# Chunked Mamba layer with FP4-quantised MLP, attention and low-rank linear blocks

A Trainium2 kernel in raw Bass, and a series of changes to it. Each change is traced through the code, then its result is given.

The sequence is cut into 16 chunks of 128 tokens, and every engine walks the same periods, -1 to 17, each of 16 slots. In period c the engines scan chunk c state by state, prepare chunk c + 1 and finish the later layers of chunks c - 1 and c - 2. For each of the 16 states PE broadcasts a row of B and a row of C into one of three `bc_ps` banks, ACT makes the decay, Pool makes the drive, the DVE scans and multiplies by C, and PE sums the result into `y_ps`. The buffers `decay` (four), `drive` (two), `dt` and `wx` (two each) rotate, and dense results pass through three PSUM banks. Order between engines in these periods comes from counting semaphores, whose thresholds `value(chunk, name, k)` computes from a fixed number of increments per chunk.

## The inputs

The reference program's inputs, by name, type and shape:

~~~text
L0_attn_x: float32 [2, 2048, 256]
L0_attn_ln1_g: float32 [256]
L0_attn_ln1_b: float32 [256]
L0_attn_in_proj_w: float32 [256, 1024]
L0_attn_conv_w: float32 [512, 1, 4]
L0_attn_conv_b: float32 [512]
L0_attn_x_proj_w: float32 [512, 48]
L0_attn_dt_proj_w: float32 [16, 512]
L0_attn_dt_proj_b: float32 [512]
L0_attn_A_log: float32 [512, 16]
L0_attn_D: float32 [512]
L0_attn_out_proj_w: float32 [512, 256]
L0_attn_ln2_g: float32 [256]
L0_attn_ln2_b: float32 [256]
L0_attn_ffn_w1: float32 [256, 1024]
L0_attn_ffn_b1: float32 [1024]
L0_attn_ffn_w2: float32 [1024, 256]
L0_attn_ffn_b2: float32 [256]
L0_ffn_w_gate: float32 [704, 256]
L0_ffn_w_up: float32 [704, 256]
L0_ffn_w_down: float32 [256, 704]
L1_attn_in_proj_weight: float32 [768, 256]
L1_attn_in_proj_bias: float32 [768]
L1_attn_out_proj_weight: float32 [256, 256]
L1_attn_out_proj_bias: float32 [256]
L1_ffn_qweights: int32 [6, 256, 256]
L1_ffn_scales: float32 [6, 256, 16]
L1_ffn_biases: float32 [6, 256]
L1_ffn_lora_a: float32 [6, 32, 256]
L1_ffn_lora_b: float32 [6, 256, 32]
L1_ffn_ln_gamma: float32 [3, 256]
L1_ffn_ln_beta: float32 [3, 256]
~~~

## The kernel

This version passes the check below. Parts that the changes do not touch are left out, as marked.

~~~python
from contextlib import ExitStack
import numpy as np
import concourse.bass as bass
from concourse import mybir
from concourse.alu_op_type import AluOpType as ALU
F32 = mybir.dt.float32
F32R = mybir.dt.float32r
I32 = mybir.dt.int32
ACT = mybir.ActivationFunctionType
AX = mybir.AxisListType
P = 128
B, L, D = 2, 2048, 256
TC = 128
NC = L // TC
TOK = B * TC
DI, NS, RK, NTAP = 512, 16, 16, 4
DG = DI // P
KD = D // P
FF = 1024
FG = FF // P
IQ = 704
IH = IQ // 2
IK = -(-IQ // P)
IL = IQ - (IK - 1) * P
QB = 16
GR = 88
NGP = IQ // GR
NH, HD = 16, 16
QKV = 3 * D
NLIN, LR = 6, 32
NROW = NLIN // 2
EPS = 1e-5
SEG = TC + 1
XW = NTAP - 1 + TC
MAGIC = 1.5 * 2 ** 22
NUDGE = float(1 - 2.0 ** -24)
USES = {
# ... lines 38 to 47 left out
OWN = {"A": -1, "B": -1, "C": -2, "M": 0, "F": 1}
NBANK = 3
NSPREAD = 3
PE_SLOT = {
# ... lines 52 to 68 left out
PERIODS = range(-1, NC + 2)
def there(chunk):
    return 0 <= chunk < NC
def place_of(group, name):
    names = [n for n, _ in USES[group]]
    at = names.index(name)
    who = USES[group][at][1]
    return at + 1, who, sum(w == who for _, w in USES[group][:at + 1])
def count(group, who=None):
    return sum(who is None or w == who for _, w in USES[group])
ORDER = [(_c + OWN[_g], _g, _n) for _c in PERIODS for _s in range(NS) for _g, _n in PE_SLOT.get(_s, [])
         if there(_c + OWN[_g])]
BANK = {_key: _k % NBANK for _k, _key in enumerate(ORDER)}
EARLIER = {_key: ORDER[_k - NBANK] for _k, _key in enumerate(ORDER) if _k >= NBANK}
PER = dict(
    f_stats=4, f_small=10, f_norm=4, u_saved=1, xp_split=1,
    sp_act=2, sp_pool=2, dtw_ready=3, conv_done=3 * DG, xc_ready=2,
    s_bias=1, h_bias=3,
    bc_spread=NS, bc_sbuf=NS, decay_ready=NS, drive_ready=2 * NS, scan_done=NS, hc_done=NS,
    carry_saved=NS, y_summed=NS + 1,
    yg_ready=2, quant_dve=24, quant_pool=6, s0_ready=1, x1_ready=1,
    op_stats=5, x1_stats=5, b0_stats=5, b1_stats=5, b2_stats=5,
    op_rstd=1, x1_rstd=1, b0_rstd=1, b1_rstd=1, b2_rstd=1, xht_ready=1, h_ready=1,
    kv_diff=2, attn_dve=12, attn_exp=2, gate_ready=1, final_ready=2, stored=16,
    x_loaded=16, x_again=16,
)
for _g in USES:
    PER["pe_" + _g] = count(_g)
    PER["act_" + _g] = count(_g, "act")
    PER["dve_" + _g] = count(_g, "dve")
def value(chunk, name, k):
    return (chunk + 1) * PER[name] + k
def program(nc, x, ln1_g, ln1_b, in_proj_w, conv_w, conv_b, x_proj_w, dt_proj_w, dt_proj_b, A_log, Dskip,
# ... lines 102 to 104 left out
    with ctx:
        def sb(name, shape, dt=F32, stack=ctx):
            return stack.enter_context(nc.sbuf_tensor(name, shape, dt))
        def sem(name):
            return ctx.enter_context(nc.semaphore(name))
# ... lines 110 to 130 left out
        dsk = sb("dsk", [P, DG])
        bf1 = sb("bf1", [P, FG])
        g1c, b1c = sb("g1c", [P, KD]), sb("b1c", [P, KD])
        g2c, b2c = sb("g2c", [P, KD]), sb("b2c", [P, KD])
        lgc, lbc = sb("lgc", [P, 3, KD]), sb("lbc", [P, 3, KD])
        aneg = sb("aneg", [P, DG, NS])
        ident = sb("ident", [P, P])
        pick = sb("pick", [64, 2 * NS], F32R)
        mhalf, epsc, mone = (sb(n, [P, 2]) for n in ("mhalf", "epsc", "mone"))
        zero8 = sb("zero8", [P, DG * B])
        y_ps = [ctx.enter_context(nc.psum_tensor(f"y_ps{j}", [P, DI], F32)) for j in range(2)]
        bc_ps = [ctx.enter_context(nc.psum_tensor(f"bc_ps{k}", [P, 2, TOK], F32)) for k in range(NSPREAD)]
        bank = [ctx.enter_context(nc.psum_tensor(f"bank{k}", [P, 512], F32)) for k in range(NBANK)]
        S = {name: sem(name) for name in PER}
        c_load, c_done, c_prep, c_pe, c_ev, c_pool = (
            sem(n) for n in ("const_loaded", "const_ready", "prep_dve", "prep_pe", "prep_evac", "prep_pool"))
        p_act = sem("prep_act")
        def fp4_dve_scale(v, src, rows, nb, amax, scl, rcp, done, wait):
            v.tensor_reduce(out=amax, in_=src, op=ALU.max, axis=AX.X, apply_absolute_value=True).then_inc(*done)
            wait()
            v.tensor_scalar(scl, amax, 1.0 / 6.0, 1e-12, ALU.mult, ALU.max).then_inc(*done)
            wait()
            v.reciprocal(rcp, scl).then_inc(*done)
            wait()
            v.tensor_scalar(rcp, rcp, NUDGE, None, ALU.mult).then_inc(*done)
        with ExitStack() as pre:
            gate_raw = sb("gate_raw", [GR, 2, NGP, D], F32, pre)
# ... lines 158 to 230 left out
            with nc.Block() as block:
                @block.sync
                def _(sp):
                    with nc.allow_non_contiguous_dma(reason="vectors laid one element a partition, once"):
                        for dst, src in loads:
                            sp.dma_start(dst, src).then_inc(c_load, 16)
                @block.gpsimd
                def _(pool):
                    nc.gpsimd.memset(ident[:, :], 0.0).then_inc(c_done, 1)
                    nc.gpsimd.memset(mhalf[:, :], -0.5).then_inc(c_done, 1)
                    nc.gpsimd.memset(epsc[:, :], EPS).then_inc(c_done, 1)
                    nc.gpsimd.memset(mone[:, :], -1.0).then_inc(c_done, 1)
                    nc.gpsimd.memset(zero8[:, :], 0.0).then_inc(c_done, 1)
                    pool.wait_ge(c_done, 5)
                    nc.gpsimd.affine_select(out=ident[:, :], in_=ident[:, :], compare_op=ALU.not_equal, fill=1.0,
                                            base=0, pattern=[[-1, P]], channel_multiplier=1).then_inc(c_done, 1)
                    for name in PER:
                        pool.sem_inc(S[name], PER[name])
                    pool.wait_ge(c_load, 16 * n_loads)
                    for n, (src, rows, nb) in enumerate(quants):
                        pool.wait_ge(c_prep, 6 * n + 4)
                        nc.gpsimd.tensor_tensor(src, src, q_rcp[0:rows, 0:nb, None].to_broadcast([rows, nb, QB]),
                                                ALU.mult).then_inc(c_pool, 1)
                        pool.wait_ge(c_ev2, 2 * n + 2)
                        nc.gpsimd.tensor_tensor(src, src, q_scl[0:rows, 0:nb, None].to_broadcast([rows, nb, QB]),
                                                ALU.mult).then_inc(c_pool, 1)
                @block.vector
                def _(dve):
                    v = nc.vector
                    dve.wait_ge(c_load, 16 * n_loads)
                    n_prep = [0]
                    def wait_prep():
                        n_prep[0] += 1
                        dve.wait_ge(c_prep, n_prep[0])
                    for n, (src, rows, nb) in enumerate(quants):
                        if n:
                            dve.wait_ge(c_pool, 2 * n)
                        fp4_dve_scale(v, src, rows, nb, q_amax[0:rows, 0:nb], q_scl[0:rows, 0:nb],
                                      q_rcp[0:rows, 0:nb], (c_prep, 1), wait_prep)
                        n_prep[0] += 1
                        dve.wait_ge(c_pool, 2 * n + 1)
                        m = qt[0:rows, 0, 0:nb * QB].rearrange("p (s b) -> p s b", b=QB)
                        v.tensor_scalar(m.bitcast(I32), src.bitcast(I32), 0x7F800000, None,
                                        ALU.bitwise_and).then_inc(c_prep, 1)
                        wait_prep()
                        v.tensor_scalar(m, m, 1.0, MAGIC, ALU.max, ALU.mult).then_inc(c_prep, 1)
                        wait_prep()
                        v.tensor_tensor(src, src, m, ALU.add).then_inc(c_ev2, 1)
                        dve.wait_ge(c_ev2, 2 * n + 1)
                        v.tensor_tensor(src, src, m, ALU.subtract).then_inc(c_ev2, 1)
                    v.tensor_scalar(l_raw[:, :, :], q_raw[:, :, :, :].rearrange("p i k d -> p (i k) d"),
                                    1.0 / 7.5, -1.0, ALU.mult, ALU.add).then_inc(c_prep, 1)
                    wait_prep()
                    lv = l_raw[:, :, :].rearrange("p i (s b) -> p (i s) b", b=QB)
                    v.tensor_tensor(lv, lv, sc_raw[:, :, :].rearrange("p i s -> p (i s)")[:, :, None]
                                    .to_broadcast([P, NLIN * KD * D // QB, QB]), ALU.mult).then_inc(c_prep, 1)
                    wait_prep()
                    dve.wait_ge(p_act, 1)
                    v.tensor_scalar(aneg[:, :, :], aneg[:, :, :], -1.0, None, ALU.mult).then_inc(c_prep, 1)
                    dve.wait_ge(c_done, 6)
                    v.tensor_copy(pick[0:32, :], ident[0:32, 0:32]).then_inc(c_prep, 1)
                    v.tensor_copy(pick[32:64, :], ident[32:64, 32:64]).then_inc(c_prep, 1)
                    for g in range(DG):
                        v.tensor_scalar(d_diag[:, g, :], ident[:, :], dsk[:, g:g + 1], None, ALU.mult)\
                            .then_inc(c_prep, 1)
                @block.scalar
                def _(act):
                    act.wait_ge(c_load, 16 * n_loads)
                    nc.scalar.activation(aneg[:, :, :], al_raw[:, :, :], ACT.Exp).then_inc(p_act, 1)
                    for n, (dst, parts) in enumerate(turns):
                        act.wait_ge(c_pe, n + 1)
                        rows, cols = parts[0][2], sum(p[1] for p in parts)
                        nc.scalar.activation(dst, bank[n % NBANK][0:rows, 0:cols], ACT.Copy).then_inc(c_ev, 1)
                    for n, (i, k) in enumerate(folds):
                        act.wait_ge(c_pe, n_turns + n + 1)
                        nc.scalar.activation(w_l[:, i, k, :], bank[(n_turns + n) % NBANK][:, 0:D], ACT.Copy)\
                            .then_inc(c_ev, 1)
                @block.tensor
                def _(pe):
                    pe.wait_ge(c_load, 16 * n_loads)
                    pe.wait_ge(c_done, 6)
                    pe.wait_ge(c_pool, 2 * len(quants))
                    for n, (dst, parts) in enumerate(turns):
                        if n >= NBANK:
                            pe.wait_ge(c_ev, n - NBANK + 1)
                        for src, rows, cols, at in parts:
                            last = nc.tensor.transpose(bank[n % NBANK][0:cols, at:at + rows], src,
                                                       ident[0:rows, 0:rows])
                        last.then_inc(c_pe, 1)
                    pe.wait_ge(c_prep, 6 * len(quants) + 2)
                    pe.wait_ge(c_ev, n_turns)
                    for n, (i, k) in enumerate(folds):
                        m = n_turns + n
                        if n >= NBANK:
                            pe.wait_ge(c_ev, m - NBANK + 1)
                        dst = bank[m % NBANK]
                        for j in range(KD):
                            nc.tensor.matmul(dst[:, j * P:(j + 1) * P], l_raw[:, i * KD + j, k * P:(k + 1) * P],
                                             ident[:, :], start=(j == 0), stop=False, skip_group_check=True)
                        nc.tensor.matmul(dst[:, 0:D], la_raw[:, i, k * P:(k + 1) * P], lb_t[:, i, :],
                                         start=False, stop=True, skip_group_check=True).then_inc(c_pe, 1)
# ... lines 332 to 336 left out
        xq_t = sb("xq_t", [P, KD, B, TC])
        sz = [sb(f"sz{p}", [P, B, DI]) for p in range(2)]
        xc = sb("xc", [P, DG, TOK])
        dt = [sb(f"dt{p}", [P, DG, TOK]) for p in range(2)]
        wx = [sb(f"wx{p}", [P, DG, TOK]) for p in range(2)]
        bc = [sb(f"bc{p}", [64, TOK], F32R) for p in range(2)]
        dtl = sb("dtl", [80, TOK])
        decay = [sb(f"decay{k}", [P, DG * B, SEG]) for k in range(4)]
        drive = [sb(f"drive{k}", [P, DG * B, SEG]) for k in range(2)]
        bc_sb = [sb(f"bc_sb{k}", [P, TOK]) for k in range(2)]
        carry = sb("carry", [P, NS, DG * B])
        wide = sb("wide", [P, FG, TOK])
        tmp_l, tmp_u = wide[:, 0:4, :], wide[:, 4:8, :]
        yg_t = wide[:, 0:4, :]
        xht = sb("xht", [P, B, D])
        s0 = sb("s0", [P, B, D])
        s0b = sb("s0b", [P, B, D])
        hb = sb("hb", [P, B, D])
        op_a = sb("op_a", [P, KD, TOK])
# ... lines 356 to 375 left out
        def filled(group, chunk, name):
            return S["pe_" + group], value(chunk, "pe_" + group, place_of(group, name)[0])
        def emptied(group, chunk, name):
            _, who, k = place_of(group, name)
            return S[f"{who}_{group}"], value(chunk, f"{who}_{group}", k)
        def dense(group, chunk, name):
            return bank[BANK[chunk, group, name]]
        def spread(chunk, n):
            return bc_ps[(chunk * NS + n) % NSPREAD]
        def fl(buf):
            return buf[:, :, :].rearrange("p j d -> p (j d)")
        def pe_body(pe, c):
# ... lines 388 to 390 left out
            def bank_free(group, chunk, name):
                g, at, n = (EARLIER[chunk, group, name][k] for k in (1, 0, 2))
                return emptied(g, at, n)
            def turn(dst, pieces, group):
                for n, src in enumerate(pieces):
                    rows = src.shape[1]
                    last = t.transpose(dst[0:rows, n * P:(n + 1) * P], src, ident[:, :])
                last.then_inc(S["pe_" + group], 1)
            def token_blocks(buf):
                return [buf[:, j, k * P:(k + 1) * P] for k in range(KD) for j in range(B)]
            def tokens(dst, lhs, rhs, kp, group, row=None):
                for j in range(B):
                    for k in range(kp):
                        last = t.matmul(dst[:, j * D:(j + 1) * D], lhs(k, j), rhs(k),
                                        start=(k == 0 and j == 0), stop=(row is None and k == kp - 1),
                                        skip_group_check=True)
                if row is not None:
                    last = t.matmul(dst[:, 0:B * D], ident[0:NROW, row:row + 1].to_broadcast([NROW, P]),
                                    b_rows[:, None, :].to_broadcast([NROW, B, D]), start=False, stop=True,
                                    skip_group_check=True)
                last.then_inc(S["pe_" + group], 1)
            def tile_of(buf):
                return lambda k, j: buf[:, k, j * P:(j + 1) * P]
# ... lines 414 to 550 left out
            def sum_y(hc, stop):
                for j in range(B):
                    for g in range(DG):
                        last = t.matmul(y_ps[j][:, g * P:(g + 1) * P], hc[:, g * B + j, 1:SEG], ident[:, :],
                                        start=False, stop=stop, is_transpose=True, skip_group_check=True)
                last.then_inc(S["y_summed"], 1)
            def skip_y():
                for j in range(B):
                    for g in range(DG):
                        last = t.matmul(y_ps[j][:, g * P:(g + 1) * P], xc[:, g, j * P:(j + 1) * P], d_diag[:, g, :],
                                        start=(g == 0), stop=False, skip_group_check=True)
                last.then_inc(S["y_summed"], 1)
            def broadcast(chunk, n):
                at = chunk * NS + n - NSPREAD
                if at >= 0:
                    pe.wait_ge(S["hc_done"], value(at // NS, "hc_done", at % NS + 1))
                dst = spread(chunk, n)
                for k, r in enumerate((n, NS + n)):
                    last = t.matmul(dst[:, k, :], pick[:, r:r + 1].to_broadcast([64, P]), bc[chunk % 2][:, :],
                                    start=(k == 0), stop=True, skip_group_check=True)
                last.then_inc(S["bc_spread"], 1)
            for s in range(NS):
                if tail and s == 0:
                    pe.wait_ge(S["hc_done"], value(tc, "hc_done", NS))
                    sum_y(decay[(NS - 1) % 4], True)
                if scan and s == 1:
# ... lines 577 to 579 left out
                if scan and s:
                    pe.wait_ge(S["hc_done"], value(c, "hc_done", s))
                    sum_y(decay[(s - 1) % 4], False)
                if scan and s + 2 < NS:
# ... lines 584 to 603 left out
        def act_body(act, c):
# ... lines 605 to 607 left out
            def two(dst, src, func, scale, bias, group):
                for k in range(2):
                    last = a_.activation(dst(k), src[:, k * TOK:(k + 1) * TOK], func, scale=scale(k), bias=bias(k))
                last.then_inc(S["act_" + group], 1)
            def copy(dst, src, group):
                a_.activation(dst[:, :, :].rearrange("p a n -> p (a n)"), src[:, :], ACT.Copy).then_inc(S["act_" + group], 1)
            def gelu_block(group, chunk, blk):
                act.wait_ge(*filled(group, chunk, f"b{blk}T"))
                two(lambda k: op_a[:, k, :], dense(group, chunk, f"b{blk}T"), ACT.Gelu, lambda k: lgc[:, blk, k:k + 1],
                    lambda k: lbc[:, blk, k:k + 1], group)
            def norm(dst, src, scale, bias):
                for j in range(B):
                    a_.activation(dst[:, j, :], src[:, j, :], ACT.Identity, scale=f_sm[:, scale, j:j + 1],
                                  bias=f_sm[:, bias, j:j + 1]).then_inc(S["f_norm"], 1)
            def state(chunk, n):
                act.wait_ge(S["bc_spread"], value(chunk, "bc_spread", n + 1))
                act.wait_ge(S["drive_ready"], value(chunk, "drive_ready", 2 * (n - 1)))
                a_.activation(bc_sb[n % 2][:, :], spread(chunk, n)[:, 0, :], ACT.Copy).then_inc(S["bc_sbuf"], 1)
                if n >= 4:
                    act.wait_ge(S["y_summed"], value(chunk, "y_summed", n - 2))
                else:
                    act.wait_ge(S["y_summed"], value(chunk - 1, "y_summed", NS + n - 2))
                for g in range(DG):
                    last = a_.activation(decay[n % 4][:, g * B:(g + 1) * B, 1:SEG],
                                         dt[chunk % 2][:, g, :].rearrange("p (b t) -> p b t", b=B), ACT.Exp,
                                         scale=aneg[:, g, n:n + 1])
                last.then_inc(S["decay_ready"], 1)
            def save_carry(chunk, n):
                act.wait_ge(S["scan_done"], value(chunk, "scan_done", n + 1))
                a_.activation(carry[:, n, :], drive[n % 2][:, :, SEG - 1], ACT.Copy).then_inc(S["carry_saved"], 1)
            for s in range(NS):
                if scan and s + 1 < NS:
                    state(c, s + 1)
                if front and s == NS - 1:
                    act.wait_ge(S["dtw_ready"], value(fc, "dtw_ready", 3))
                    state(fc, 0)
                if scan and s:
# ... lines 645 to 647 left out
                if last_tail:
# ... lines 649 to 652 left out
                    if s == 9:
                        act.wait_ge(*emptied("C", uc, "b2b"))
                        if tail:
                            act.wait_ge(S["x1_ready"], value(tc, "x1_ready", 1))
                        a_.activation(gate[:, :, :], h[p][:, :, :], ACT.Silu).then_inc(S["gate_ready"], 1)
                if scan:
                    if s == 2:
                        act.wait_ge(*filled("M", c, "xqT"))
                        a_.activation(xq_t[:, :, :, :].rearrange("p k b t -> p (k b t)"), dense("M", c, "xqT")[:, :],
                                      ACT.Copy).then_inc(S["act_M"], 1)
                    if s in (3, 4):
                        j = s - 3
# ... lines 665 to 668 left out
                if tail:
                    if s == 1:
                        for m in range(2):
                            act.wait_ge(*filled("A", tc, f"ygT{m}"))
                            a_.activation(yg_t[:, 2 * m:2 * m + 2, :].rearrange("p a n -> p (a n)"),
                                          dense("A", tc, f"ygT{m}")[:, :], ACT.Copy).then_inc(S["act_A"], 1)
                    if s == 4:
                        act.wait_ge(*filled("A", tc, "u2T"))
# ... lines 677 to 700 left out
                if front:
# ... lines 702 to 718 left out
                    if s == 8:
                        for m in range(2):
                            act.wait_ge(*emptied("F", fc, f"xi{2 * m + 1}"))
                            xm = xc[:, 2 * m:2 * m + 2, :].rearrange("p a n -> p (a n)")
                            a_.activation(xm, xm, ACT.Silu).then_inc(S["xc_ready"], 1)
                        for j in range(B):
                            act.wait_ge(*filled("F", fc, f"z{j}"))
# ... lines 726 to 731 left out
                    if s == 9:
                        act.wait_ge(*filled("F", fc, "xp"))
                        b_ = dense("F", fc, "xp")
                        act.wait_ge(S["bc_spread"], value(c - 1, "bc_spread", NS) if c > 0 else 0)
                        a_.activation(bc[q][:, :], b_[0:64, 0:TOK], ACT.Copy)
                        a_.activation(dtl[64:80, :], b_[64:80, 0:TOK], ACT.Copy).then_inc(S["xp_split"], 1)
                if scan and s == 10:
                    for m in range(3):
                        act.wait_ge(*filled("M", c, f"hqT{m}"))
                        b_ = dense("M", c, f"hqT{m}")
                        if m < 2:
                            a_.activation(hq_t[:, 2 * m:2 * m + 2, :].rearrange("p a n -> p (a n)"), b_[:, :],
                                          ACT.Copy).then_inc(S["act_M"], 1)
                        else:
                            a_.activation(hq_t[:, 4, :], b_[:, 0:TOK], ACT.Copy)
                            a_.activation(hq_t[0:IL, 5, :], b_[0:IL, TOK:2 * TOK], ACT.Copy).then_inc(S["act_M"], 1)
                if scan and s == 11:
                    act.wait_ge(*filled("M", c, "dn"))
                    if last_tail:
                        act.wait_ge(S["final_ready"], value(uc, "final_ready", 1))
                    if tail:
                        act.wait_ge(S["x1_ready"], value(tc, "x1_ready", 1))
                    a_.activation(fl(gate), dense("M", c, "dn")[:, :], ACT.Silu).then_inc(S["act_M"], 1)
                if front and s == 11:
                    if tail:
                        act.wait_ge(*filled("A", tc, "f2"))
                    if there(c - 1):
                        act.wait_ge(S["decay_ready"], value(c - 1, "decay_ready", NS))
                    for m in range(2):
                        act.wait_ge(*filled("F", fc, f"dt{m}"))
                        b_ = dense("F", fc, f"dt{m}")
                        for k in range(2):
                            g = 2 * m + k
                            a_.activation(tmp_l[:, g, :], b_[:, k * TOK:(k + 1) * TOK], ACT.Abs, bias=dtb[:, g:g + 1])
                            last = a_.activation(dt[q][:, g, :], b_[:, k * TOK:(k + 1) * TOK], ACT.Relu,
                                                 bias=dtb[:, g:g + 1])
                        last.then_inc(S["act_F"], 1)
                    act.wait_ge(*emptied("F", fc, "dt1"))
                    if there(c - 1):
                        act.wait_ge(S["drive_ready"], value(c - 1, "drive_ready", 2 * NS))
                    a_.activation(wx[q][:, :, :], tmp_l, ACT.Exp, scale=-1.0).then_inc(S["sp_act"], 1)
                    act.wait_ge(S["sp_act"], value(fc, "sp_act", 1))
                    a_.activation(tmp_l, wx[q][:, :, :], ACT.Ln, bias=1.0).then_inc(S["sp_act"], 1)
        def pool_body(pool, c):
            g_ = nc.gpsimd
            tc, uc, fc, p, q = c - 1, c - 2, c + 1, c % 2, (c + 1) % 2
            scan, tail, front = there(c), there(tc), there(fc)
            def drive_state(chunk, n):
                pool.wait_ge(S["bc_sbuf"], value(chunk, "bc_sbuf", n + 1))
                pool.wait_ge(S["hc_done"], value(chunk, "hc_done", n - 1))
                pool.wait_ge(S["carry_saved"], value(chunk, "carry_saved", n - 1))
                d = drive[n % 2]
                g_.tensor_tensor(d[:, :, 0], carry[:, n, :], zero8[:, :], ALU.add).then_inc(S["drive_ready"], 1)
                g_.tensor_tensor(d[:, :, 1:SEG].rearrange("p (g b) t -> p g b t", b=B),
                                 wx[chunk % 2][:, :, :].rearrange("p g (b t) -> p g b t", b=B),
                                 bc_sb[n % 2][:, :].rearrange("p (b t) -> p b t", b=B)[:, None, :, :]
                                 .to_broadcast([P, DG, B, TC]), ALU.mult).then_inc(S["drive_ready"], 1)
            def blocks(buf, n):
                return buf[:, 0:n, None].to_broadcast([P, n, QB])
            def scale_in(chunk, src, dst, nb, dve_at):
                pool.wait_ge(S["quant_dve"], value(chunk, "quant_dve", dve_at))
                g_.tensor_tensor(dst, src, blocks(rcp, nb), ALU.mult).then_inc(S["quant_pool"], 1)
            def scale_out(chunk, src, dst, nb, dve_at):
                pool.wait_ge(S["quant_dve"], value(chunk, "quant_dve", dve_at))
                g_.tensor_tensor(dst, src, blocks(scl, nb), ALU.mult).then_inc(S["quant_pool"], 1)
            def bias_h(chunk, blk):
                g_.tensor_tensor(hb[:, :, :], h[chunk % 2][:, :, :], b_l[:, blk, None, :].to_broadcast([P, B, D]),
                                 ALU.add).then_inc(S["h_bias"], 1)
            def root(name, of, chunk):
                pool.wait_ge(S[of], value(chunk, of, 5))
                g_.tensor_tensor(rstd[:, :], veps[:, :], mhalf[:, :], ALU.pow).then_inc(S[name], 1)
            for s in range(NS):
                if scan and s + 1 < NS:
                    drive_state(c, s + 1)
                if front and s == NS - 1:
                    pool.wait_ge(S["dtw_ready"], value(fc, "dtw_ready", 3))
                    drive_state(fc, 0)
                if scan:
                    if s == 1:
                        qv = q1[:, 0:B * D].rearrange("p (s b) -> p s b", b=QB)
                        scale_out(c, qv, qv, B * D // QB, 8)
                    if s in (5, 7):
                        j = (s - 5) // 2
                        if j == 0:
                            pool.wait_ge(*filled("M", c, "xqT"))
                        scale_in(c, hq[:, j, :].rearrange("p (s b) -> p s b", b=QB),
                                 q1.rearrange("p (s b) -> p s b", b=QB), IQ // QB, 12 + 8 * j)
# ... lines 819 to 822 left out
                if tail and s == 11:
                    pool.wait_ge(*emptied("B", tc, "qkv3"))
                    if scan:
                        pool.wait_ge(*filled("M", c, "hqT2"))
                    for part, dst in ((1, kd_), (2, vd_)):
                        pv = [lin[:, j, :].rearrange("p (h c d) -> p h c d", c=3, d=HD)[:, :, part, :] for j in range(B)]
                        g_.tensor_tensor(dst.rearrange("p (h d) -> p h d", d=HD), pv[0], pv[1],
                                         ALU.subtract).then_inc(S["kv_diff"], 1)
                if front:
                    if s == 3:
                        pool.wait_ge(S["f_stats"], value(fc, "f_stats", 4))
                        pool.wait_ge(S["f_norm"], value(fc - 1, "f_norm", 4))
                        mean, var = f_mv[:, :, 0], f_mv[:, :, 1]
                        r = [f_sm[:, k, :] for k in range(8)]
# ... lines 837 to 848 left out
                        for k, step in enumerate(steps):
                            if k:
                                pool.wait_ge(S["f_small"], value(fc, "f_small", k))
                            step().then_inc(S["f_small"], 1)
                    if s == 12:
                        pool.wait_ge(S["sp_act"], value(fc, "sp_act", 1))
                        g_.tensor_scalar(tmp_u, wx[q][:, :, :], 1.0, -1.0, ALU.add, ALU.add).then_inc(S["sp_pool"], 1)
                        pool.wait_ge(S["sp_pool"], value(fc, "sp_pool", 1))
                        g_.tensor_tensor(tmp_u, wx[q][:, :, :], tmp_u, ALU.subtract).then_inc(S["sp_pool"], 1)
                    if s == 15:
                        if tail:
                            pool.wait_ge(S["attn_dve"], value(tc, "attn_dve", 12))
                        scale_in(fc, xn[q][:, :, :].rearrange("p j (s b) -> p (j s) b", b=QB),
                                 q1[:, 0:B * D].rearrange("p (s b) -> p s b", b=QB), B * D // QB, 4)
                if tail:
                    if s == 2:
                        root("op_rstd", "op_stats", tc)
                        g_.tensor_tensor(s0b[:, :, :], s0[:, :, :], b_f2[:, None, :].to_broadcast([P, B, D]),
                                         ALU.add).then_inc(S["s_bias"], 1)
                    if s == 9:
                        pool.wait_ge(S["h_ready"], value(tc, "h_ready", 1))
                        if there(uc):
                            pool.wait_ge(*emptied("C", uc, "b2b"))
                        bias_h(tc, 0)
                    if s == 14:
                        pool.wait_ge(*emptied("B", tc, "b0b"))
                        bias_h(tc, 1)
                    if s == 7:
                        root("x1_rstd", "x1_stats", tc)
                    if s == 10:
                        root("b0_rstd", "b0_stats", tc)
                    if s == 15:
                        root("b1_rstd", "b1_stats", tc)
                if there(uc) and s == 4:
                    root("b2_rstd", "b2_stats", uc)
                    pool.wait_ge(*emptied("C", uc, "b1b"))
                    bias_h(uc, 2)
        def dve_body(dve, c):
            v = nc.vector
            tc, uc, fc, p, q = c - 1, c - 2, c + 1, c % 2, (c + 1) % 2
            scan, tail, last_tail, front = there(c), there(tc), there(uc), there(fc)
            def scan_state(n):
                dve.wait_ge(S["decay_ready"], value(c, "decay_ready", n + 1))
                dve.wait_ge(S["drive_ready"], value(c, "drive_ready", 2 * n + 2))
                dec, drv = decay[n % 4], drive[n % 2]
                v.tensor_tensor_scan(drv[:, :, :].rearrange("p s t -> p (s t)"), dec[:, :, :].rearrange("p s t -> p (s t)"),
                                     drv[:, :, :].rearrange("p s t -> p (s t)"), 0.0, ALU.mult, ALU.add)\
                    .then_inc(S["scan_done"], 1)
                dve.wait_ge(S["scan_done"], value(c, "scan_done", n + 1))
                dve.wait_ge(S["bc_spread"], value(c, "bc_spread", n + 1))
                v.tensor_tensor(dec[:, :, 1:SEG].rearrange("p (g b) t -> p g b t", b=B),
                                drv[:, :, 1:SEG].rearrange("p (g b) t -> p g b t", b=B),
                                spread(c, n)[:, 1, :].rearrange("p (b t) -> p b t", b=B)[:, None, :, :]
                                .to_broadcast([P, DG, B, TC]), ALU.mult).then_inc(S["hc_done"], 1)
            def stats(src, st, mv, name, chunk):
                for j in range(B):
                    v.bn_stats(st[:, j, :], src[:, j, :]).then_inc(S[name], 1)
                dve.wait_ge(S[name], value(chunk, name, 2))
                for j in range(B):
                    v.bn_aggr(mv[:, j, :], st[:, j, :]).then_inc(S[name], 1)
            def norm_stats(src, name, chunk):
                stats(src, t_st, t_mv, name, chunk)
                dve.wait_ge(S[name], value(chunk, name, 4))
                v.tensor_scalar(veps[:, :], t_mv[:, :, 1], EPS, None, ALU.add).then_inc(S[name], 1)
            def norm_apply(dst, src, name, chunk, done):
                dve.wait_ge(S[name], value(chunk, name, 1))
                for j in range(B):
                    last = v.tensor_scalar(dst[:, j, :], src[:, j, :], t_mv[:, j, 0:1], rstd[:, j:j + 1],
                                           ALU.subtract, ALU.mult)
                last.then_inc(S[done], 1)
            def halves(b_):
                return b_[:, :].rearrange("p (j d) -> p j d", j=B)
            def quant_scale(chunk, src, nb, base):
                n = [base]
                def wait():
                    n[0] += 1
                    dve.wait_ge(S["quant_dve"], value(chunk, "quant_dve", n[0]))
                fp4_dve_scale(v, src, P, nb, amax[:, 0:nb], scl[:, 0:nb], rcp[:, 0:nb], (S["quant_dve"], 1), wait)
            def quant_round(chunk, cols, base, pool_at):
                a, m = q1[:, 0:cols], q2[:, 0:cols]
                dve.wait_ge(S["quant_pool"], value(chunk, "quant_pool", pool_at))
                v.tensor_scalar(m.bitcast(I32), a.bitcast(I32), 0x7F800000, None, ALU.bitwise_and)\
                    .then_inc(S["quant_dve"], 1)
                dve.wait_ge(S["quant_dve"], value(chunk, "quant_dve", base + 1))
                v.tensor_scalar(m, m, 1.0, MAGIC, ALU.max, ALU.mult).then_inc(S["quant_dve"], 1)
                dve.wait_ge(S["quant_dve"], value(chunk, "quant_dve", base + 2))
                v.tensor_tensor(a, a, m, ALU.add).then_inc(S["quant_dve"], 1)
                dve.wait_ge(S["quant_dve"], value(chunk, "quant_dve", base + 3))
                v.tensor_tensor(a, a, m, ALU.subtract).then_inc(S["quant_dve"], 1)
            def head(buf, j, part):
                return buf[:, j, :].rearrange("p (h c d) -> p h c d", c=3, d=HD)[:, :, part, :]
            def up_times_gate(j):
                for half in range(2):
                    dve.wait_ge(*filled("M", c, f"u{j}{half}"))
                    dve.wait_ge(*emptied("M", c, f"g{j}{half}"))
                    hs = hq[:, j, half * IH:(half + 1) * IH]
                    v.tensor_tensor(hs, hs, dense("M", c, f"u{j}{half}")[:, 0:IH], ALU.mult).then_inc(S["dve_M"], 1)
            def add_block(group, chunk, blk):
                name = f"b{blk}b"
                dve.wait_ge(*filled(group, chunk, name))
                dve.wait_ge(S["h_bias"], value(chunk, "h_bias", blk + 1))
                v.tensor_tensor(fl(h[chunk % 2]), dense(group, chunk, name)[:, :], fl(hb), ALU.add)\
                    .then_inc(S["dve_" + group], 1)
# ... lines 952 to 1068 left out
            def front_slot(s):
# ... lines 1070 to 1079 left out
                if s == 13:
                    dve.wait_ge(S["sp_act"], value(fc, "sp_act", 2))
                    v.tensor_tensor(dt[q][:, :, :], dt[q][:, :, :], tmp_l, ALU.add).then_inc(S["dtw_ready"], 1)
                    dve.wait_ge(S["sp_pool"], value(fc, "sp_pool", 2))
                    dve.wait_ge(S["dtw_ready"], value(fc, "dtw_ready", 1))
                    v.tensor_tensor(dt[q][:, :, :], dt[q][:, :, :], tmp_u, ALU.add).then_inc(S["dtw_ready"], 1)
                    dve.wait_ge(S["dtw_ready"], value(fc, "dtw_ready", 2))
                    v.tensor_tensor(wx[q][:, :, :], dt[q][:, :, :], xc[:, :, :], ALU.mult).then_inc(S["dtw_ready"], 1)
                if s == 14:
                    quant_scale(fc, xn[q][:, :, :].rearrange("p j (s b) -> p (j s) b", b=QB), B * D // QB, 0)
# ... lines 1090 to 1132 left out
        with nc.Block() as block:
            @block.sync
            def _(sp):
                for c in PERIODS:
                    sp_body(sp, c)
                sp.wait_ge(S["stored"], value(NC - 1, "stored", 16))
            @block.gpsimd
            def _(pool):
                nc.gpsimd.memset(carry[:, :, :], 0.0).then_inc(c_done, 1)
                nc.gpsimd.memset(u_t[:, :, :, 0:NTAP - 1].rearrange("p k b t -> p (k b) t"), 0.0).then_inc(c_done, 1)
                pool.wait_ge(c_done, 8)
                for c in PERIODS:
                    pool_body(pool, c)
            @block.scalar
            def _(act):
                for c in PERIODS:
                    act_body(act, c)
            @block.tensor
            def _(pe):
                for c in PERIODS:
                    pe_body(pe, c)
            @block.vector
            def _(dve):
                for k in range(4):
                    nc.vector.memset(decay[k][:, :, 0], 0.0).then_inc(c_prep, 1)
                dve.wait_ge(c_prep, 6 * 3 + 5 + DG + 4)
                for c in PERIODS:
                    dve_body(dve, c)
_INS = ['L0_attn_x', 'L0_attn_ln1_g', 'L0_attn_ln1_b', 'L0_attn_in_proj_w', 'L0_attn_conv_w', 'L0_attn_conv_b',
# ... lines 1162 to 1167 left out
def kernel(**inputs):
# ... lines 1169 to 1172 left out
    for name in _INS:
        a = np.ascontiguousarray(inputs[name])
        arrays[f"in_{name}_dram"] = a
        args.append(nc.dram_tensor(f"in_{name}_dram", a.shape, mybir.dt.from_np(a.dtype), kind="ExternalInput").ap())
    o = nc.dram_tensor("out_0_dram", (B, L, D), F32, kind="ExternalOutput").ap()
# ... lines 1178 to 1181 left out
~~~

## The check

Each version is built for the chip and then run in the instruction-level simulator with its race detector on. The run must end, and the outputs must be finite and agree with the reference within bounds. A version can fail by a data race (a PSUM bank conflict among them), a semaphore race, a deadlock, NaN or inf, wrong values, a read of memory that it has not written, or a refusal by the build. The simulator fills memory that was never written with NaN and refuses most reads of bytes that still belong to an earlier tile.

## Change 1, to the kernel above

~~~diff
--- before.py
+++ after.py
@@ -895,7 +895,6 @@
                                      drv[:, :, :].rearrange("p s t -> p (s t)"), 0.0, ALU.mult, ALU.add)\
                     .then_inc(S["scan_done"], 1)
                 dve.wait_ge(S["scan_done"], value(c, "scan_done", n + 1))
-                dve.wait_ge(S["bc_spread"], value(c, "bc_spread", n + 1))
                 v.tensor_tensor(dec[:, :, 1:SEG].rearrange("p (g b) t -> p g b t", b=B),
                                 drv[:, :, 1:SEG].rearrange("p (g b) t -> p g b t", b=B),
                                 spread(c, n)[:, 1, :].rearrange("p (b t) -> p b t", b=B)[:, None, :, :]
@@ -1140,7 +1139,7 @@
             def _(pool):
                 nc.gpsimd.memset(carry[:, :, :], 0.0).then_inc(c_done, 1)
                 nc.gpsimd.memset(u_t[:, :, :, 0:NTAP - 1].rearrange("p k b t -> p (k b) t"), 0.0).then_inc(c_done, 1)
-                pool.wait_ge(c_done, 8)
+                pool.wait_ge(c_done, 7)
                 for c in PERIODS:
                     pool_body(pool, c)
             @block.scalar
~~~

The change drops the DVE's wait on `bc_spread` before the multiply that reads `spread(c, n)[:, 1, :]`, and lowers Pool's last wait on `c_done` from 8 to 7. Two things are to be checked: whether the remaining waits in `scan_state` imply that both matmuls into `spread(c, n)` have finished, and whether every reader of `carry` and `u_t` is still ordered after its memset.

`broadcast` issues two matmuls into `dst[:, k, :]`, and only the second carries `.then_inc(S["bc_spread"], 1)`. The TensorE page of the Trainium skill has matmuls complete in program order, so count n + 1 means that both halves are written. ACT's `state` waits for that count before its copy raises `bc_sbuf`, and Pool's `drive_state` waits for `bc_sbuf` before its second instruction, the product, raises `drive_ready` to 2n + 2. The DVE waits for exactly that value ahead of the scan, so half 1 is written when the multiply reads it.

Five memsets and `affine_select` bring `c_done` to 6; the `carry` memset is the seventh increment and the `u_t` memset the eighth. The Trainium skill's GPSIMD page has each core take instructions in order and an instruction complete when all eight cores are done. Count 7 is therefore the `carry` memset, ahead of the read in `drive_state(0, 0)`. The `u_t` memset stays queued ahead of all of `pool_body`, so every increment by which Pool releases another engine still follows it.

Verdict: it passes the check.

Result: the version passed the check.

## Change 2, on top of change 1

~~~diff
--- before.py
+++ after.py
@@ -84,7 +84,7 @@
     f_stats=4, f_small=10, f_norm=4, u_saved=1, xp_split=1,
     sp_act=2, sp_pool=2, dtw_ready=3, conv_done=3 * DG, xc_ready=2,
     s_bias=1, h_bias=3,
-    bc_spread=NS, bc_sbuf=NS, decay_ready=NS, drive_ready=2 * NS, scan_done=NS, hc_done=NS,
+    bc_spread=NS, decay_ready=NS, drive_ready=NS, carry_in=NS, scan_done=NS, hc_done=NS,
     carry_saved=NS, y_summed=NS + 1,
     yg_ready=2, quant_dve=24, quant_pool=6, s0_ready=1, x1_ready=1,
     op_stats=5, x1_stats=5, b0_stats=5, b1_stats=5, b2_stats=5,
@@ -287,7 +287,7 @@
                     wait_prep()
                     dve.wait_ge(p_act, 1)
                     v.tensor_scalar(aneg[:, :, :], aneg[:, :, :], -1.0, None, ALU.mult).then_inc(c_prep, 1)
-                    dve.wait_ge(c_done, 6)
+                    dve.wait_ge(c_done, 5)
                     v.tensor_copy(pick[0:32, :], ident[0:32, 0:32]).then_inc(c_prep, 1)
                     v.tensor_copy(pick[32:64, :], ident[32:64, 32:64]).then_inc(c_prep, 1)
                     for g in range(DG):
@@ -308,7 +308,7 @@
                 @block.tensor
                 def _(pe):
                     pe.wait_ge(c_load, 16 * n_loads)
-                    pe.wait_ge(c_done, 6)
+                    pe.wait_ge(c_done, 5)
                     pe.wait_ge(c_pool, 2 * len(quants))
                     for n, (dst, parts) in enumerate(turns):
                         if n >= NBANK:
@@ -343,7 +343,6 @@
         dtl = sb("dtl", [80, TOK])
         decay = [sb(f"decay{k}", [P, DG * B, SEG]) for k in range(4)]
         drive = [sb(f"drive{k}", [P, DG * B, SEG]) for k in range(2)]
-        bc_sb = [sb(f"bc_sb{k}", [P, TOK]) for k in range(2)]
         carry = sb("carry", [P, NS, DG * B])
         wide = sb("wide", [P, FG, TOK])
         tmp_l, tmp_u = wide[:, 0:4, :], wide[:, 4:8, :]
@@ -620,9 +619,8 @@
                     a_.activation(dst[:, j, :], src[:, j, :], ACT.Identity, scale=f_sm[:, scale, j:j + 1],
                                   bias=f_sm[:, bias, j:j + 1]).then_inc(S["f_norm"], 1)
             def state(chunk, n):
-                act.wait_ge(S["bc_spread"], value(chunk, "bc_spread", n + 1))
-                act.wait_ge(S["drive_ready"], value(chunk, "drive_ready", 2 * (n - 1)))
-                a_.activation(bc_sb[n % 2][:, :], spread(chunk, n)[:, 0, :], ACT.Copy).then_inc(S["bc_sbuf"], 1)
+                act.wait_ge(S["hc_done"], value(chunk, "hc_done", n - 1))
+                a_.activation(drive[n % 2][:, :, 0], carry[:, n, :], ACT.Copy).then_inc(S["carry_in"], 1)
                 if n >= 4:
                     act.wait_ge(S["y_summed"], value(chunk, "y_summed", n - 2))
                 else:
@@ -768,7 +766,7 @@
                         last.then_inc(S["act_F"], 1)
                     act.wait_ge(*emptied("F", fc, "dt1"))
                     if there(c - 1):
-                        act.wait_ge(S["drive_ready"], value(c - 1, "drive_ready", 2 * NS))
+                        act.wait_ge(S["drive_ready"], value(c - 1, "drive_ready", NS))
                     a_.activation(wx[q][:, :, :], tmp_l, ACT.Exp, scale=-1.0).then_inc(S["sp_act"], 1)
                     act.wait_ge(S["sp_act"], value(fc, "sp_act", 1))
                     a_.activation(tmp_l, wx[q][:, :, :], ACT.Ln, bias=1.0).then_inc(S["sp_act"], 1)
@@ -776,16 +774,6 @@
             g_ = nc.gpsimd
             tc, uc, fc, p, q = c - 1, c - 2, c + 1, c % 2, (c + 1) % 2
             scan, tail, front = there(c), there(tc), there(fc)
-            def drive_state(chunk, n):
-                pool.wait_ge(S["bc_sbuf"], value(chunk, "bc_sbuf", n + 1))
-                pool.wait_ge(S["hc_done"], value(chunk, "hc_done", n - 1))
-                pool.wait_ge(S["carry_saved"], value(chunk, "carry_saved", n - 1))
-                d = drive[n % 2]
-                g_.tensor_tensor(d[:, :, 0], carry[:, n, :], zero8[:, :], ALU.add).then_inc(S["drive_ready"], 1)
-                g_.tensor_tensor(d[:, :, 1:SEG].rearrange("p (g b) t -> p g b t", b=B),
-                                 wx[chunk % 2][:, :, :].rearrange("p g (b t) -> p g b t", b=B),
-                                 bc_sb[n % 2][:, :].rearrange("p (b t) -> p b t", b=B)[:, None, :, :]
-                                 .to_broadcast([P, DG, B, TC]), ALU.mult).then_inc(S["drive_ready"], 1)
             def blocks(buf, n):
                 return buf[:, 0:n, None].to_broadcast([P, n, QB])
             def scale_in(chunk, src, dst, nb, dve_at):
@@ -801,11 +789,6 @@
                 pool.wait_ge(S[of], value(chunk, of, 5))
                 g_.tensor_tensor(rstd[:, :], veps[:, :], mhalf[:, :], ALU.pow).then_inc(S[name], 1)
             for s in range(NS):
-                if scan and s + 1 < NS:
-                    drive_state(c, s + 1)
-                if front and s == NS - 1:
-                    pool.wait_ge(S["dtw_ready"], value(fc, "dtw_ready", 3))
-                    drive_state(fc, 0)
                 if scan:
                     if s == 1:
                         qv = q1[:, 0:B * D].rearrange("p (s b) -> p s b", b=QB)
@@ -888,9 +871,18 @@
             tc, uc, fc, p, q = c - 1, c - 2, c + 1, c % 2, (c + 1) % 2
             scan, tail, last_tail, front = there(c), there(tc), there(uc), there(fc)
             def scan_state(n):
+                dec, drv = decay[n % 4], drive[n % 2]
+                if n == 0:
+                    dve.wait_ge(S["dtw_ready"], value(c, "dtw_ready", 3))
+                dve.wait_ge(S["bc_spread"], value(c, "bc_spread", n + 1))
+                dve.wait_ge(S["carry_saved"], value(c, "carry_saved", n - 1))
+                v.tensor_tensor(drv[:, :, 1:SEG].rearrange("p (g b) t -> p g b t", b=B),
+                                wx[c % 2][:, :, :].rearrange("p g (b t) -> p g b t", b=B),
+                                spread(c, n)[:, 0, :].rearrange("p (b t) -> p b t", b=B)[:, None, :, :]
+                                .to_broadcast([P, DG, B, TC]), ALU.mult).then_inc(S["drive_ready"], 1)
+                dve.wait_ge(S["drive_ready"], value(c, "drive_ready", n + 1))
+                dve.wait_ge(S["carry_in"], value(c, "carry_in", n + 1))
                 dve.wait_ge(S["decay_ready"], value(c, "decay_ready", n + 1))
-                dve.wait_ge(S["drive_ready"], value(c, "drive_ready", 2 * n + 2))
-                dec, drv = decay[n % 4], drive[n % 2]
                 v.tensor_tensor_scan(drv[:, :, :].rearrange("p s t -> p (s t)"), dec[:, :, :].rearrange("p s t -> p (s t)"),
                                      drv[:, :, :].rearrange("p s t -> p (s t)"), 0.0, ALU.mult, ALU.add)\
                     .then_inc(S["scan_done"], 1)
~~~

The change moves the drive multiply from Pool to the DVE and the carry-column copy to ACT, removes `bc_sb`, and lowers two `c_done` waits to 5. Two things are to be checked: whether both writers of `drive[n % 2]` follow all readers of state n-2 and precede the scan, and whether the DVE and PE read `ident` only after `affine_select` has finished.

In `state`, ACT writes column 0 of `drive[n % 2]` after `hc_done` n - 1, which covers the scan and multiply of state n - 2; at n = 0 and 1 it reaches back to states 14 and 15 of the previous chunk. The DVE writes columns 1 to 128 after `carry_saved` n - 1, ACT's read for state n - 2. Its own reads of n - 2 are over, since it has since waited for `scan_done` of n - 1, queued behind them. Ahead of the scan stand `drive_ready` n + 1 and `carry_in` n + 1, one increment a state each, so both parts are in place. The `carry` column that ACT now reads is its own save of the chunk before, behind the DVE's `carry_saved` waits that `hc_done` implies; for chunk 0 it is Pool's memset, ahead of `sp_pool`, `dtw_ready` 3 and so `state(0, 0)`.

`affine_select` is the sixth `c_done` increment, so count 5 alone does not cover it. Pool's quant products follow it on the queue and raise `c_pool`. The term `6 * 3` in the DVE's last `c_prep` wait shows three quants: the DVE has waited for `c_pool` 5, and PE for 6, before reading `ident`. By the Trainium skill's GPSIMD page the cores work in order and all must finish, so `affine_select` is done.

Verdict: it passes the check.

Result: the version passed the check.

## Change 3, on top of change 2

~~~diff
--- before.py
+++ after.py
@@ -137,7 +137,6 @@
         ident = sb("ident", [P, P])
         pick = sb("pick", [64, 2 * NS], F32R)
         mhalf, epsc, mone = (sb(n, [P, 2]) for n in ("mhalf", "epsc", "mone"))
-        zero8 = sb("zero8", [P, DG * B])
         y_ps = [ctx.enter_context(nc.psum_tensor(f"y_ps{j}", [P, DI], F32)) for j in range(2)]
         bc_ps = [ctx.enter_context(nc.psum_tensor(f"bc_ps{k}", [P, 2, TOK], F32)) for k in range(NSPREAD)]
         bank = [ctx.enter_context(nc.psum_tensor(f"bank{k}", [P, 512], F32)) for k in range(NBANK)]
@@ -240,8 +239,7 @@
                     nc.gpsimd.memset(mhalf[:, :], -0.5).then_inc(c_done, 1)
                     nc.gpsimd.memset(epsc[:, :], EPS).then_inc(c_done, 1)
                     nc.gpsimd.memset(mone[:, :], -1.0).then_inc(c_done, 1)
-                    nc.gpsimd.memset(zero8[:, :], 0.0).then_inc(c_done, 1)
-                    pool.wait_ge(c_done, 5)
+                    pool.wait_ge(c_done, 4)
                     nc.gpsimd.affine_select(out=ident[:, :], in_=ident[:, :], compare_op=ALU.not_equal, fill=1.0,
                                             base=0, pattern=[[-1, P]], channel_multiplier=1).then_inc(c_done, 1)
                     for name in PER:
@@ -875,7 +873,6 @@
                 if n == 0:
                     dve.wait_ge(S["dtw_ready"], value(c, "dtw_ready", 3))
                 dve.wait_ge(S["bc_spread"], value(c, "bc_spread", n + 1))
-                dve.wait_ge(S["carry_saved"], value(c, "carry_saved", n - 1))
                 v.tensor_tensor(drv[:, :, 1:SEG].rearrange("p (g b) t -> p g b t", b=B),
                                 wx[c % 2][:, :, :].rearrange("p g (b t) -> p g b t", b=B),
                                 spread(c, n)[:, 0, :].rearrange("p (b t) -> p b t", b=B)[:, None, :, :]
~~~

The change removes `zero8` with its memset, lowers Pool's first `c_done` wait to 4, and drops the DVE's `carry_saved` wait in `scan_state`. Two things are to be checked: whether the remaining waits order `save_carry`'s read of `drive[n % 2]` for state n-2 before the DVE's drive multiply overwrites it, and whether every `c_done` threshold still covers the writes its waiter needs.

`save_carry` for state n - 2 reads column `SEG - 1` = 128 of `drive[n % 2]` on ACT once `scan_done` covers that state, and it reports through `carry_saved`. The DVE's multiply for state n writes columns 1 to 128 of the same buffer. Take chunk 0, n = 2. Directly ahead of the multiply stands only the third `bc_spread` of the chunk, and in `broadcast(0, 2)` `at` is -1, so PE skips its `hc_done` wait. From state 1 the DVE holds `carry_in` 2 and `decay_ready` 2, both from `state(0, 1)`, which opens ACT's slot 0 and does not wait for the scan of state 0. The waits for count 3 come after the multiply.

So the scan of state 0 releases ACT's read, the DVE goes on through state 1, and its next write to `drive[0]` is unordered with that read.

The `c_done` thresholds hold: four memsets give 4, `affine_select` gives 5, and the memsets of `carry` and `u_t` give 7. The race on `drive[0]` decides.

Verdict: it fails with a data race.

Result: the version failed with a data race.

~~~text
RaceCondition: Single-core race (core 0)
WRITE(drive0) without proper synchronization with prior op READ(drive0) which is Activation instruction #78, but this WRITE is only synchronized with Activation instructions through #72.
Prior Instruction I-1629 : ACT Activation wait:S[scan_done]>=17 out=[dt.float32@carry_set:[[128, 128], [1, 8]]] in=[dt.float32@drive0_set+128:[[1032, 128], [129, 8]], 0, 1, 0] func=ActivationFunctionType.Copy  update:S[carry_saved]++1
Current Instruction I-13495 : DVE TensorTensor wait:S[bc_spread]>=19 out=[dt.float32@drive0_set+1:[[1032, 128], [129, 8], [1, 128]]] in=[dt.float32@wx0_set:[[1024, 128], [1, 1024]], dt.float32@bc_ps2_set:[[512, 128], [0, 4], [1, 256]]] op=AluOpType.mult  update:S[drive_ready]++1
~~~
